# A change to a kernel

A Trainium2 kernel in raw Bass. Each change is traced through the code before it is run; then its result is given, and at the end why.

## The inputs

From the reference program:

~~~python
kernel_name = 'mk_sandwich_d1_jaxref_r4_a9b903'
_drawn_inputs = setup_inputs
def setup_inputs(seed: int=0):
    np.random.seed(seed)
    _w = jnp.asarray
    def _L0_attn_setup():
        import jax, jax.numpy as jnp
        import numpy as np
        N_HEADS = 16
        WINDOW = 64
        GLOBAL_IDX = np.array([0])
        def _global_local_mask(seq_len):
            i = jnp.arange(seq_len)[:, None]
            j = jnp.arange(seq_len)[None, :]
            g = jnp.asarray(GLOBAL_IDX)
            row_global = jnp.isin(jnp.arange(seq_len), g)
            allowed = (jnp.abs(i - j) <= WINDOW) | row_global[:, None] | row_global[None, :]
            return allowed
        key = jax.random.key(seed)
        ks = jax.random.split(key, 9)
        B, S, D = (1, 512, 256)
        w = 0.02
        return {'x': jax.random.normal(ks[0], (B, S, D), jnp.float32), 'Wq': jax.random.normal(ks[1], (D, D), jnp.float32) * w, 'bq': jnp.zeros((D,), jnp.float32), 'Wk': jax.random.normal(ks[2], (D, D), jnp.float32) * w, 'bk': jnp.zeros((D,), jnp.float32), 'Wv': jax.random.normal(ks[3], (D, D), jnp.float32) * w, 'bv': jnp.zeros((D,), jnp.float32), 'Wo': jax.random.normal(ks[4], (D, D), jnp.float32) * w, 'bo': jnp.zeros((D,), jnp.float32)}
    _L0_attn_in = _L0_attn_setup()
    def _L0_ffn_setup():
        import jax, jax.numpy as jnp
        import numpy as np
        B, N, D = (4, 512, 256)
        SPARSITY = 0.01
        key = jax.random.key(seed)
        k1, k2, k3 = jax.random.split(key, 3)
        x = jax.random.normal(k1, (B, N, D), dtype=jnp.float32)
        spatial = jax.random.normal(k2, (D, D), dtype=jnp.float32) * 0.02
        freq = jnp.fft.fft(spatial, axis=-1)
        k = int(D * SPARSITY)
        mag = jnp.abs(freq)
        kth = jax.lax.top_k(mag, k)[0][:, -1:]
        w_sparse = jnp.where(mag >= kth, freq, 0.0 + 0j)
        bias = jax.random.normal(k3, (D,), dtype=jnp.float32) * 0.01
        return {'x': x, 'w_freq_real': jnp.real(w_sparse).astype(jnp.float32), 'w_freq_imag': jnp.imag(w_sparse).astype(jnp.float32), 'bias': bias}
    _L0_ffn_in = _L0_ffn_setup()
    _d = {'L0_attn_x': _L0_attn_in['x'], 'L0_attn_Wq': _L0_attn_in['Wq'], 'L0_attn_bq': _L0_attn_in['bq'], 'L0_attn_Wk': _L0_attn_in['Wk'], 'L0_attn_bk': _L0_attn_in['bk'], 'L0_attn_Wv': _L0_attn_in['Wv'], 'L0_attn_bv': _L0_attn_in['bv'], 'L0_attn_Wo': _L0_attn_in['Wo'], 'L0_attn_bo': _L0_attn_in['bo'], 'L0_ffn_w_freq_real': _L0_ffn_in['w_freq_real'], 'L0_ffn_w_freq_imag': _L0_ffn_in['w_freq_imag'], 'L0_ffn_bias': _L0_ffn_in['bias']}
    _x0 = _d['L0_attn_x']
    _d['L0_attn_x'] = jax.random.normal(jax.random.fold_in(jax.random.key(seed), 1), (1, 4096, 256), dtype=_x0.dtype)
    del _x0
    return _d
def setup_inputs(seed=0):
    import zlib
    import numpy as np
    out = dict(_drawn_inputs(seed))
    spreads = {'L0_attn_bq': (0.0, 0.8),
     'L0_attn_bk': (0.0, 0.8),
     'L0_attn_bv': (0.0, 0.1),
     'L0_attn_bo': (0.0, 0.1)}
    factors = {'L0_attn_Wq': 7.05, 'L0_attn_Wk': 6.71, 'L0_ffn_bias': 7.063}
    for name, (base, spread) in spreads.items():
        noise = np.random.default_rng([zlib.crc32(name.encode()), seed]).standard_normal(out[name].shape)
        drawn = base * np.exp(spread * noise) if base else spread * noise
        out[name] = jnp.asarray(drawn.astype(out[name].dtype))
    for name, factor in factors.items():
        out[name] = (out[name] * factor).astype(out[name].dtype)
    return out
~~~

## The kernel

This version passes the check below. Parts that the changes do not touch are left out, as marked.

~~~python
from contextlib import ExitStack
import numpy as np
import concourse.bass as bass
from concourse import mybir
F32 = mybir.dt.float32
BF16 = mybir.dt.bfloat16
ALU = mybir.AluOpType
ACT = mybir.ActivationFunctionType
AX = mybir.AxisListType
S, D, H = 4096, 256, 16
DH = D // H
DV = DH + 1
WIN = 64
P = 128
EPS = 1e-5
NEG = -1e30
SCALE = DH ** -0.5
DC = D // P
NT = S // P
SP_ = S + 2 * WIN
C1 = 512
N1 = S // C1
B1 = C1 // P
C2 = 256
NF = S // C2
BF = C2 // P
KF = C2 + 2 * WIN
RING = 4
BODY = RING * BF
LEAD = 4
AW = 3 * WIN
NG = 4
QPARTS = (0, 0, 0, 1, 1, 2)
KPARTS = (0, 1, 2, 0, 1, 0)
R_PROD = 16 * len(QPARTS)
R_PAD = R_PROD
R_MAX = R_PROD + 1
K_MAXPASS = R_PAD + 1
K_PROB = R_MAX + 2
S_PV = 2
S_OV = NG + 1
S_T1 = NG + S_PV
S_DIV = 7
S_T2 = 8
S_WO = 9
S_ST1 = 10
S_RT1 = 11
S_Z1 = 12
S_X1 = 13
S_ST2 = 14
S_RT2 = 15
S_H2 = 16
S_T3 = 17
S_FF = 18
S_ST3 = 21
S_RT3 = 22
S_Z3 = 24
S_RES = 25
S_OUT = 26
def build(nc, x, Wq, bq, Wk, bk, Wv, bv, Wo, bo, w_re, w_im, ff_bias, ident_d, mask_d, krows_d,
          cos_d, sin_d, out):
    q_parts = nc.dram_tensor("q_parts", [3, D, S], BF16, kind="Internal").ap()
    k_parts = nc.dram_tensor("k_parts", [3, D, SP_], BF16, kind="Internal").ap()
    krows_b = nc.dram_tensor("krows_b", [3, SP_], BF16, kind="Internal").ap()
    v_rows = nc.dram_tensor("v_rows", [SP_, H * DV], F32, kind="Internal").ap()
    ctx = ExitStack()
    with ctx:
        def sb(name, shape, dt=F32):
            return ctx.enter_context(nc.sbuf_tensor(name, shape, dt))
        def sem(name):
            return ctx.enter_context(nc.semaphore(name))
        ident = sb("ident", [P, P])
        ident_b = sb("ident_b", [P, P], BF16)
        mask_f = sb("mask_f", [P, 4 * WIN])
        mask_b = sb("mask_b", [P, 4 * WIN], BF16)
        wq, wk, wv, wo = (sb(n, [P, DC, D]) for n in ("wq", "wk", "wv", "wo"))
        mff = sb("mff", [P, DC, D])
        bqk = sb("bqk", [P, 2, DC])
        bv_all, bo_all, bf_all = (sb(n, [P, D]) for n in ("bv_all", "bo_all", "bf_all"))
        minus_half = sb("minus_half", [P, B1])
        psA = ctx.enter_context(nc.psum_tensor("psA", [P, 2, 512], F32))
        psB = [ctx.enter_context(nc.psum_tensor(f"psB{i}", [P, 512], F32)) for i in range(2)]
        psV = ctx.enter_context(nc.psum_tensor("psV", [P, 512], F32))
        psT = ctx.enter_context(nc.psum_tensor("psT", [P, 512], F32))
        psX = ctx.enter_context(nc.psum_tensor("psX", [P, 512], F32))
        psY = ctx.enter_context(nc.psum_tensor("psY", [P, 512], F32))
        s0 = sb("s0", [P, NT + 1, H])
        b = dict(locals())
        stage0(nc, b)
        with ExitStack() as own:
            stage1(nc, own, b)
        with ExitStack() as own:
            stage2(nc, own, b)
        with ExitStack() as own:
            stage3(nc, own, b)
def stage0(nc, b):
    with ExitStack() as own:
        def sb(name, shape):
            return own.enter_context(nc.sbuf_tensor(name, shape, F32))
        wre, wim, cosm, sinm = (sb(n, [P, DC, D]) for n in ("wre", "wim", "cosm", "sinm"))
        nsin = sb("nsin", [P, DC, D])
        grT, giT = sb("grT", [P, DC, D]), sb("giT", [P, DC, D])
        zb = own.enter_context(nc.sbuf_tensor("zb", [P, 3 * DC * WIN], BF16))
        zf = sb("zf", [WIN, H * DV])
        krows = sb("krows", [3, SP_])
        krows_h = own.enter_context(nc.sbuf_tensor("krows_h", [3, SP_], BF16))
        weights_in, consts_in = (own.enter_context(nc.semaphore(n)) for n in ("weights_in", "consts_in"))
        pads_out, zeros_set, const_set, nsin_set, g_done, g_copied, m_done, m_set = (
            own.enter_context(nc.semaphore(n)) for n in (
                "pads_out", "zeros_set", "const_set", "nsin_set", "g_done", "g_copied", "m_done", "m_set"))
        block = own.enter_context(nc.Block())
        rows = "(c p) n -> p c n"
        @block.sync
        def _(sp):
            for dst, src in ((wre, b["w_re"]), (wim, b["w_im"]), (cosm, b["cos_d"]), (sinm, b["sin_d"])):
                sp.dma_start(dst[:, :, :], src.rearrange(rows, p=P)).then_inc(weights_in, 16)
            sp.dma_start(b["ident"][:, :], b["ident_d"]).then_inc(consts_in, 16)
            sp.dma_start(krows[:, :], b["krows_d"]).then_inc(consts_in, 16)
            for i in range(2):
                sp.dma_start(b["mask_f"][:, i * 2 * WIN:(i + 1) * 2 * WIN], b["mask_d"]).then_inc(consts_in, 16)
            for i, src in enumerate((b["bq"], b["bk"])):
                for c in range(DC):
                    sp.dma_start(b["bqk"][:, i, c:c + 1], src[c * P:(c + 1) * P].rearrange("(p a) -> p a", a=1))\
                        .then_inc(consts_in, 16)
            for dst, src in ((b["wq"], b["Wq"]), (b["wk"], b["Wk"]), (b["wv"], b["Wv"]), (b["wo"], b["Wo"])):
                sp.dma_start(dst[:, :, :], src.rearrange(rows, p=P)).then_inc(consts_in, 16)
            for dst, src in ((b["bv_all"], b["bv"]), (b["bo_all"], b["bo"]), (b["bf_all"], b["ff_bias"])):
                sp.dma_start(dst[:, :], src.rearrange("(a n) -> a n", a=1).broadcast_to([P, D])).then_inc(consts_in, 16)
            sp.wait_ge(zeros_set, 2)
            for at in (0, WIN + S):
                sp.dma_start(b["k_parts"][:, :, at:at + WIN].rearrange("t (c p) n -> p (t c) n", p=P),
                             zb[:, :].rearrange("p (t n) -> p t n", n=WIN)).then_inc(pads_out, 16)
                sp.dma_start(b["v_rows"][at:at + WIN, :], zf[:, :]).then_inc(pads_out, 16)
            sp.wait_ge(nsin_set, 5)
# ... lines 135 to 138 left out
        def _(pool):
            nc.gpsimd.memset(b["minus_half"][:, :], -0.5).then_inc(const_set, 1)
            pool.wait_ge(const_set, 1)
# ... lines 142 to 161 left out
        def _(pe):
            pe.wait_ge(weights_in, 16 * 4)
            pe.wait_ge(nsin_set, 1)
            for ps, terms in ((b["psB"][0], ((wre, cosm), (wim, sinm))), (b["psB"][1], ((wim, cosm), (wre, nsin)))):
                for o in range(DC):
                    for i, (w, f) in enumerate(terms):
                        for c in range(DC):
                            mm = nc.tensor.matmul(ps[:, o * D:(o + 1) * D], w[:, c, o * P:(o + 1) * P], f[:, c, :],
                                                  start=(i + c == 0), stop=(i == 1 and c == DC - 1))
                mm.then_inc(g_done, 1)
            pe.wait_ge(g_copied, 2)
            for o in range(DC):
                for i, (g, f) in enumerate(((grT, cosm), (giT, nsin))):
                    for c in range(DC):
                        mm = nc.tensor.matmul(b["psT"][:, o * D:(o + 1) * D], g[:, c, o * P:(o + 1) * P], f[:, c, :],
                                              start=(i + c == 0), stop=(i == 1 and c == DC - 1))
            mm.then_inc(m_done, 1)
def stage1(nc, own, b):
    def sb(name, shape, dt=F32):
        return own.enter_context(nc.sbuf_tensor(name, shape, dt))
# ... lines 182 to 193 left out
    CREDIT = {"h_done": 2, "turned": 2, "hT_copied": 1, "part1_done": 2, "left_done": 2,
              "part3_done": 4, "v_done": 4, "v_copied": 2}
    s = {n: own.enter_context(nc.semaphore(n)) for n in (
        "stats_done", "aggr_done", "var_done", "rstd_done", "h_done", "turned", "hT_copied", "qk_done",
        "v_done", "part1_done", "left_done", "part2_done", "part3_done", "v_copied", "ones_set", "passed")}
    x_in = [own.enter_context(nc.semaphore(f"x_in{i}")) for i in range(2)]
    qk_out = [own.enter_context(nc.semaphore(f"qk_out{i}")) for i in range(4)]
    v_out = [own.enter_context(nc.semaphore(f"v_out{i}")) for i in range(2)]
# ... lines 202 to 204 left out
    PAIRS = N1 // 2
    def after(eng, name, n):
        eng.wait_ge(s[name], n + CREDIT.get(name, 0))
    def apart(eng):
        eng.sem_inc(s["passed"], 1)
    def chunks(eng, body):
        with eng.Fori(0, PAIRS - 1) as i:
            for par in range(2):
                body(i * 2 + par, par, i, False)
        for par in range(2):
            body(N1 - 2 + par, par, PAIRS - 1, True)
# ... lines 216 to 223 left out
        def load(c, par):
            after(sp, "h_done", c - 1)
            sp.dma_start(xc[:, par, :, :],
                         b["x"][0, bass.ds(c * C1, C1), :].rearrange("(j p) d -> p j d", p=P)).then_inc(x_in[par], 16)
        def body(c, par, use, last):
            if not last:
                load(c + 2, par)
            for w, (dst, pad) in enumerate(((b["q_parts"], 0), (b["k_parts"], WIN))):
                after(sp, "part3_done", c * 2 + w + 1)
                for t in range(3):
                    sp.dma_start(dst[t, :, bass.ds(c * C1 + pad, C1)].rearrange("(o p) n -> p o n", p=P),
                                 part[:, par, w, t, :, :]).then_inc(qk_out[2 * par + w], 16)
            after(sp, "v_copied", c * 2 + 2)
            sp.dma_start(b["v_rows"][bass.ds(c * C1 + WIN, C1), :].rearrange("(j p) n -> p j n", p=P),
                         vrow[:, par, :, :, :].rearrange("p j h d -> p j (h d)")).then_inc(v_out[par], 16)
        load(0, 0)
        load(1, 1)
        chunks(sp, body)
        for w in range(2):
            sp.wait_ge(v_out[w], 16 * (PAIRS + 1))
        for w in range(4):
            sp.wait_ge(qk_out[w], 48 * (PAIRS + 1))
    @block.vector
    def _(dve):
        ones = vrow[:, :, :, :, DH:DV].rearrange("p a j h d -> p (a j h) d")
        nc.vector.memset(ones, 1.0).then_inc(s["ones_set"], 1)
        for j in range(2):
            nc.vector.tensor_copy(bv2[:, j, :], b["bv_all"][:, :]).then_inc(s["ones_set"], 1)
        dve.wait_ge(s["ones_set"], 3)
        def norm(c, par, use):
            dve.wait_ge(x_in[par], use * 16 + 16)
            for j in range(B1):
                nc.vector.bn_stats(st1[:, j, :], xc[:, par, j, :]).then_inc(s["stats_done"], 1)
            for j in range(B1):
                after(dve, "stats_done", c * B1 + j + 1)
                apart(dve)
                nc.vector.bn_aggr(mv1[:, j, :], st1[:, j, :]).then_inc(s["aggr_done"], 1)
            after(dve, "aggr_done", c * B1 + B1)
            nc.vector.tensor_scalar(ve1[:, :], mv1[:, :, 1], EPS, None, ALU.add).then_inc(s["var_done"], 1)
            after(dve, "rstd_done", c + 1)
            after(dve, "turned", c - 1)
            for j in range(B1):
                op = nc.vector.tensor_scalar(hc[:, par, j, :], xc[:, par, j, :], mv1[:, j, 0:1], rs1[:, j:j + 1],
                                             ALU.subtract, ALU.mult)
            op.then_inc(s["h_done"], 1)
            after(dve, "h_done", c + 1)
        def body(c, par, use, last):
            if not (last and par == 1):
                norm(c + 1, 1 - par, use + par)
            for w in range(2):
                after(dve, "part1_done", c * 2 + w + 1)
                after(dve, "part3_done", c * 2 + w - 3)
                nc.vector.tensor_tensor(left[:, par, w], full[:, w], part[:, par, w, 0], ALU.subtract)\
                    .then_inc(s["left_done"], 1)
                after(dve, "left_done", c * 2 + w + 1)
                nc.vector.tensor_copy(part[:, par, w, 1], left[:, par, w]).then_inc(s["part2_done"], 1)
            dve.wait_ge(v_out[par], 16 * use + 16)
            for half in range(2):
                after(dve, "v_done", c * 2 + half + 1)
                nc.vector.tensor_tensor(
                    vrow[:, par, 2 * half:2 * half + 2, :, 0:DH].rearrange("p j h d -> p (j h) d"),
                    psVV[half][:, :].rearrange("p (g d) -> p g d", d=DH),
                    bv2[:, :, :].rearrange("p j (h d) -> p (j h) d", d=DH), ALU.add).then_inc(s["v_copied"], 1)
        norm(0, 0, 0)
        chunks(dve, body)
    @block.gpsimd
    def _(pool):
        def rstd(c):
            after(pool, "var_done", c + 1)
            nc.gpsimd.tensor_tensor(rs1[:, :], ve1[:, :], b["minus_half"][:, :], ALU.pow).then_inc(s["rstd_done"], 1)
        def body(c, par, use, last):
            if not (last and par == 1):
                rstd(c + 1)
            for w in range(2):
                after(pool, "part2_done", c * 2 + w + 1)
                nc.gpsimd.tensor_tensor(part[:, par, w, 2], left[:, par, w], part[:, par, w, 1], ALU.subtract)\
                    .then_inc(s["part3_done"], 1)
        rstd(0)
        chunks(pool, body)
    @block.scalar
    def _(act):
        def hT_copy(c, par):
            after(act, "turned", c + 1)
            after(act, "v_done", c * 2 - 2)
            nc.scalar.copy(hT[:, par, :, :], b["psA"][:, :, :]).then_inc(s["hT_copied"], 1)
        def body(c, par, use, last):
            if not (last and par == 1):
                hT_copy(c + 1, 1 - par)
            for w in range(2):
                act.wait_ge(s["qk_done"], c * 2 + w + 1)
                after(act, "left_done", c * 2 + w - 1)
                act.wait_ge(qk_out[2 * par + w], 48 * use + 48)
                for o in range(DC):
                    for dst in (full[:, w, o, :], part[:, par, w, 0, o, :]):
                        op = nc.scalar.activation(dst, psQK[w][o][:, :], ACT.Identity, bias=b["bqk"][:, w, o:o + 1],
                                                  scale=(SCALE, 1.0)[w])
                op.then_inc(s["part1_done"], 1)
        hT_copy(0, 0)
        chunks(act, body)
    @block.tensor
    def _(pe):
        def turn(c, par):
            after(pe, "h_done", c + 1)
            after(pe, "hT_copied", c)
            for j in range(B1):
                for d in range(DC):
                    op = nc.tensor.transpose(b["psA"][:, d, j * P:(j + 1) * P], hc[:, par, j, d * P:(d + 1) * P],
                                             b["ident"][:, :])
            op.then_inc(s["turned"], 1)
        def body(c, par, use, last):
            if not (last and par == 1):
                turn(c + 1, 1 - par)
            after(pe, "hT_copied", c + 1)
            for w, weight in enumerate((b["wq"], b["wk"])):
                after(pe, "part1_done", c * 2 + w - 1)
                for o in range(DC):
                    for d in range(DC):
                        op = nc.tensor.matmul(psQK[w][o][:, :], weight[:, d, o * P:(o + 1) * P], hT[:, par, d, :],
                                              start=(d == 0), stop=(d == DC - 1))
                op.then_inc(s["qk_done"], 1)
            for half in range(2):
                after(pe, "v_copied", c * 2 + half - 1)
                for j in range(2):
                    t = half * 2 + j
                    for d in range(DC):
                        op = nc.tensor.matmul(psVV[half][:, j * D:(j + 1) * D], hT[:, par, d, t * P:(t + 1) * P],
                                              b["wv"][:, d, :], start=(d == 0), stop=(d == DC - 1))
                op.then_inc(s["v_done"], 1)
        turn(0, 0)
        chunks(pe, body)
def stage2(nc, own, b):
    def sb(name, shape, dt=F32):
        return own.enter_context(nc.sbuf_tensor(name, shape, dt))
    q_st = sb("q_st", [P, RING, H, C2], BF16)
    k_st = sb("k_st", [P, RING, H, KF], BF16)
    v_st = sb("v_st", [P, RING, BF + 1, H, DV])
    k0 = sb("k0", [P, H], BF16)
    q0 = sb("q0", [P, H], BF16)
    v0_all = sb("v0_all", [P, H, DV])
    nmax = sb("nmax", [P, 2, BF, H])
    gsc = sb("gsc", [P, 2, BF, H])
    ngsc = sb("ngsc", [P, BF, H])
    nshift = sb("nshift", [P, BF, H])
    hilo = sb("hilo", [P, 2, BF, 2, H], BF16)
    shift = sb("shift", [P, BF, H])
    earg = sb("earg", [P, 2, BF, H])
    eglob = sb("eglob", [P, RING, BF, H])
    shiftT = sb("shiftT", [2 * H, 2, C2], BF16)
    prob = sb("prob", [P, NG, 4, 2, P])
    gpart = sb("gpart", [P, 2, H, DV])
    oslot = sb("oslot", [P, NG, P])
    osum = sb("osum", [P, 2, H, DV])
    rden = sb("rden", [P, 2, H])
    on = sb("on", [P, 2, D])
    oT = sb("oT", [P, DC, P])
    att = sb("att", [P, 2, D])
    z1 = sb("z1", [P, 2, D])
    xin = sb("xin", [P, 4, D])
    x1 = sb("x1", [P, 4, D])
    h2 = sb("h2", [P, 2, D])
    h2T = sb("h2T", [P, DC, P])
    yff = sb("yff", [P, 2, D])
    z3 = sb("z3", [P, 2, D])
    res = sb("res", [P, 2, D])
    st = sb("st", [P, 3, 2, 6])
    mv = sb("mv", [P, 3, 2, 2])
    ve = sb("ve", [P, 3, 2])
    rs = sb("rs", [P, 3, 2])
    CREDIT = {"a_read": 2, "exp_done": 2, "pv_done": 4, "ov_done": 1, "t1_done": 1, "osum_done": 2,
              "e2_done": 1, "e3_done": 3, "wo_done": 1, "ff_done": 1, "att_read": 1, "ff_read": 3,
              "eg_done": 2, "gp_done": 8}
    s = {n: own.enter_context(nc.semaphore(n)) for n in (
        "a_done",
        "a_read",
        "shift_step",
        "shT_done",
        "eg_done",
        "b_done",
        "exp_done",
        "sel_done",
        "pv_done",
        "ov_done",
        "t1_done",
        "gp_done",
        "osum_done",
        "rden_done", "on_done",
        "t2_done",
        "e2_done",
        "wo_done",
        "att_read",
        "x1_done",
        "t3_done",
        "e3_done",
        "ff_done",
        "ff_read",
        "res_done",
        "first_rows", "cleared", "passed")}
    for n in ("stat_done", "aggr_done", "var_done", "rstd_done", "z_done"):
        for which in range(3):
            s[n, which] = own.enter_context(nc.semaphore(f"{n}{which}"))
    frame_in = [own.enter_context(nc.semaphore(f"frame_in{i}")) for i in range(RING)]
    v_in = [own.enter_context(nc.semaphore(f"v_in{i}")) for i in range(RING)]
    x_in = [own.enter_context(nc.semaphore(f"xblock_in{i}")) for i in range(4)]
    shift_in = [own.enter_context(nc.semaphore(f"shift_in{i}")) for i in range(2)]
    out_st = [own.enter_context(nc.semaphore(f"out_st{i}")) for i in range(2)]
    v0_in = own.enter_context(nc.semaphore("v0_in"))
    FRAME_DMAS = len(QPARTS) + len(KPARTS) + 1
    block = own.enter_context(nc.Block())
    BODIES = NT // BODY
    SLOTS = NG * BODY
    def after(eng, name, n):
        eng.wait_ge(s[name], n + CREDIT.get(name, 0))
    def apart(eng):
        eng.sem_inc(s["passed"], 1)
    def bodies(eng, step):
        for slot in range(SLOTS):
            step(slot, 0, True, False)
        with eng.Fori(1, BODIES - 1) as i:
            for slot in range(SLOTS):
                step(slot, i, False, False)
        for slot in range(SLOTS + S_OUT + 1 - NG):
            step(slot, BODIES - 1, False, True)
    def main(slot):
        return divmod(slot, NG) if slot < SLOTS else None
    def at(slot, offset, first):
        k, rest = divmod(slot - offset, NG)
        return k if rest == 0 and k < BODY and (k >= 0 or not first) else None
    def before(k, mine, other, last):
        n = (NG * k + mine - other) // NG + 1
        return min(n, BODY) if last else n
    def ahead(k, last):
        return not last or k + LEAD < BODY
    @block.sync
    def _(sp):
        for name, n in CREDIT.items():
            sp.sem_inc(s[name], n)
        for i in range(2):
            sp.sem_inc(shift_in[i], 32)
            sp.sem_inc(out_st[i], 16)
        def load_frame(f, r):
            for i, t in enumerate(QPARTS):
                sp.dma_start(q_st[16 * i:16 * i + 16, r, :, :],
                             b["q_parts"][t, :, bass.ds(f * C2, C2)].rearrange("(h d) n -> d h n", d=DH))\
                    .then_inc(frame_in[r], 16)
            for i, t in enumerate(KPARTS):
                sp.dma_start(k_st[16 * i:16 * i + 16, r, :, :],
                             b["k_parts"][t, :, bass.ds(f * C2, KF)].rearrange("(h d) n -> d h n", d=DH))\
                    .then_inc(frame_in[r], 16)
            sp.dma_start(k_st[R_PAD:R_MAX + 2, r, :, :],
                         b["krows_b"][:, bass.ds(f * C2, KF)].rearrange("r (a n) -> r a n", a=1)
                         .broadcast_to([3, H, KF])).then_inc(frame_in[r], 16)
        def load_v(f, r):
            sp.dma_start(v_st[:, r, :, :, :].rearrange("p t h d -> p t (h d)"),
                         b["v_rows"][bass.ds(f * C2, (BF + 1) * P), :].rearrange("(t p) n -> p t n", p=P))\
                .then_inc(v_in[r], 16)
        def load_x(n, k):
            sp.dma_start(xin[:, k % 4, :], b["x"][0, bass.ds(n * P, P), :]).then_inc(x_in[k % 4], 16)
        def place_shifts(i, kf):
            after(sp, "shT_done", i * RING + kf + 1)
            for part in range(2):
                sp.dma_start(q_st[R_MAX + part:R_MAX + part + 1, kf % RING, :, :],
                             shiftT[part * H:part * H + H, kf % 2, :]).then_inc(shift_in[kf % 2], 16)
        def step(slot, i, first, last):
            base = i * BODY
            if main(slot):
                k, g = main(slot)
                if k % 2 == 0 and g == 2:
                    if ahead(k, last) or k == LEAD:
                        place_shifts(i, (k + LEAD) // BF - 1)
            k = at(slot, S_OV + 1, first)
            if k is not None and k % BF == BF - 1 and (not last or k < 0):
                after(sp, "b_done", 8 * (base + k) + 8)
                load_frame((i + 1) * RING + k // BF, k // BF % RING)
                after(sp, "pv_done", 4 * (base + k) + 4)
                load_v((i + 1) * RING + k // BF, k // BF % RING)
            k = at(slot, S_X1 + 1, first)
            if k is not None and (not last or k + 4 < BODY):
                after(sp, "x1_done", base + k + 1)
                load_x(base + k + 4, k)
            k = at(slot, S_OUT, first)
            if k is not None:
                after(sp, "res_done", base + k + 1)
# ... lines 506 to 520 left out
    def _(pe):
        def maxima(i, km, u):
# ... lines 523 to 539 left out
            if u == 0:
# ... lines 541 to 543 left out
                op = query0(r, j)
            if u == 5 and km % BF == 0 and km > 0:
                op = turn_shifts(i, km)
            op.then_inc(s["a_done"], 1)
        def query0(r, j):
            for h in range(H):
                op = nc.tensor.matmul(b["psA"][:, 0, 2 * AW + H + h:2 * AW + H + h + 1],
                                      k_st[0:R_PROD, r, h, j * P:j * P + P], q0[0:R_PROD, h:h + 1],
                                      start=True, stop=True)
            return op
        def turn_shifts(i, km):
            kf = km // BF - 1
            after(pe, "shift_step", 6 * (i * RING + kf) + 4)
            for j in range(BF):
                op = nc.tensor.transpose(
                    b["psA"][0:2 * H, 1, 2 * AW + j * WIN:2 * AW + (j + 1) * WIN].bitcast(BF16),
                    hilo[:, kf % 2, j, :, :].rearrange("p a h -> p (a h)"), b["ident_b"][:, :])
            return op
        def scores(n, k, u):
            r, j = k // BF % RING, k % BF
            after(pe, "exp_done", 8 * n + u - 1)
            for hh in range(2):
                for t in range(2):
                    c = (hh * 2 + t) * P
                    op = nc.tensor.matmul(b["psB"][u % 2][:, c:c + P],
                                          k_st[0:K_PROB, r, 2 * u + hh, (j + t) * P:(j + t + 1) * P],
                                          q_st[0:K_PROB, r, 2 * u + hh, j * P:j * P + P], start=True, stop=True)
            op.then_inc(s["b_done"], 1)
        def values(n, k, g):
            r, j = k // BF % RING, k % BF
            after(pe, "sel_done", 8 * n + 2 * g + 2)
            if g == 0:
                after(pe, "ov_done", n)
            for t in range(2):
                for hq in range(4):
                    op = nc.tensor.matmul(b["psV"][32 * hq:32 * hq + DV, g * P:g * P + P], v_st[:, r, j + t, 4 * g + hq, :],
                                          prob[:, g, hq, t, :], start=(t == 0), stop=(t == 1), skip_group_check=True)
            op.then_inc(s["pv_done"], 1)
        def step(slot, i, first, last):
            base = i * BODY
            if main(slot):
                k, g = main(slot)
                n = base + k
                if ahead(k, last):
                    maxima(i, k + LEAD, 2 * g)
                elif k == LEAD and g == 0:
                    after(pe, "a_read", 8 * NT)
                    query0(RING - 1, BF).then_inc(s["a_done"], 1)
                elif k == LEAD and g == 2:
                    after(pe, "a_read", 8 * NT + 1)
                    turn_shifts(i, k + LEAD).then_inc(s["a_done"], 1)
                if g == 0 and k % BF == 0:
                    pe.wait_ge(shift_in[k // BF % 2], (i * (RING // 2) + k // BF // 2 + 2) * 32)
                    pe.wait_ge(v_in[k // BF], 16 * (i + 1))
# ... lines 598 to 600 left out
                scores(n, k, 2 * g + 1)
            if slot - S_PV < SLOTS and not (first and slot < S_PV):
                k, g = divmod(slot - S_PV, NG)
                values(base + k, k, g)
            if (k := at(slot, S_T3, first)) is not None:
                n = base + k
                after(pe, ("z_done", 1), n + 1)
                after(pe, "e3_done", n)
                after(pe, "e2_done", base + before(k, S_T3, S_T2, last))
                for c in range(DC):
                    op = nc.tensor.transpose(b["psX"][:, D + c * P:D + c * P + P], h2[:, k % 2, c * P:c * P + P], b["ident"][:, :])
                op.then_inc(s["t3_done"], 1)
            if (k := at(slot, S_FF, first)) is not None:
                n = base + k
                after(pe, "e3_done", n + 1)
                after(pe, "ff_read", n)
                after(pe, "att_read", base + before(k, S_FF, S_WO, last))
                for c in range(DC):
                    op = nc.tensor.matmul(b["psY"][:, D:2 * D], h2T[:, c, :], b["mff"][:, c, :], start=(c == 0), stop=(c == DC - 1))
                op.then_inc(s["ff_done"], 1)
            if (k := at(slot, S_T1, first)) is not None:
                n = base + k
                after(pe, "ov_done", n + 1)
                after(pe, "osum_done", n)
                for g in range(NG):
                    op = nc.tensor.transpose(b["psT"][:, g * P:g * P + P], oslot[:, g, :], b["ident"][:, :])
                op.then_inc(s["t1_done"], 1)
            if (k := at(slot, S_T2, first)) is not None:
                n = base + k
                after(pe, "on_done", n + 1)
                after(pe, "e2_done", n)
                after(pe, "e3_done", base + before(k, S_T2, S_T3, last))
                for c in range(DC):
                    op = nc.tensor.transpose(b["psX"][:, c * P:c * P + P], on[:, k % 2, c * P:c * P + P], b["ident"][:, :])
                op.then_inc(s["t2_done"], 1)
            if (k := at(slot, S_WO, first)) is not None:
                n = base + k
                after(pe, "e2_done", n + 1)
                after(pe, "att_read", n)
                after(pe, "ff_read", base + before(k, S_WO, S_FF, last))
                for c in range(DC):
                    op = nc.tensor.matmul(b["psY"][:, 0:D], oT[:, c, :], b["wo"][:, c, :], start=(c == 0), stop=(c == DC - 1))
                op.then_inc(s["wo_done"], 1)
        for m in range(LEAD):
            for u in range(2 * NG):
                maxima(0, m, u)
        bodies(pe, step)
    @block.vector
    def _(dve):
        def take_maxima(i, km, u):
            m, j, fp, bank = i * BODY + km, km % BF, km // BF % 2, u % 2
            after(dve, "a_done", 8 * m + u + 1)
            if u == 0:
                nc.vector.tensor_copy(gsc[:, fp, j, :], b["psA"][:, 0, 2 * AW:2 * AW + H])
                take_query0(m)
            if u == 5 and km % BF == 0 and km > 0:
                copy_shifts(i, km)
            nc.vector.tensor_reduce(out=nmax[:, fp, j, 2 * u:2 * u + 2],
                                    in_=b["psA"][:, bank, 0:2 * AW].rearrange("p (h k) -> p h k", h=2),
                                    axis=AX.X, op=ALU.max, negate=True).then_inc(s["a_read"], 1)
        def take_query0(m):
            return nc.vector.tensor_copy(b["s0"][:, bass.ds(m, 1), :].rearrange("p a h -> p (a h)"),
                                         b["psA"][:, 0, 2 * AW + H:2 * AW + 2 * H])
        def copy_shifts(i, km):
            kf = km // BF - 1
            dve.wait_ge(shift_in[kf % 2], (i * (RING // 2) + kf // 2 + 1) * 32)
            return nc.vector.tensor_copy(shiftT[:, kf % 2, :], b["psA"][0:2 * H, 1, 2 * AW:512].bitcast(BF16))\
                .then_inc(s["shT_done"], 1)
        def find_shifts(i, km):
            f, fp = i * RING + km // BF, km // BF % 2
            after(dve, "a_read", 8 * (i * BODY + km) + 8)
            nc.vector.tensor_scalar(ngsc[:, :, :], gsc[:, fp], -1.0, None, ALU.mult).then_inc(s["shift_step"], 1)
            after(dve, "shift_step", 6 * f + 1)
            nc.vector.tensor_tensor(nshift[:, :, :], nmax[:, fp], ngsc[:, :, :], ALU.min).then_inc(s["shift_step"], 1)
            after(dve, "shift_step", 6 * f + 2)
            nc.vector.tensor_copy(hilo[:, fp, :, 0, :], nshift[:, :, :]).then_inc(s["shift_step"], 1)
            after(dve, "shift_step", 6 * f + 3)
            nc.vector.tensor_tensor(hilo[:, fp, :, 1, :], nshift[:, :, :], hilo[:, fp, :, 0, :], ALU.subtract)\
                .then_inc(s["shift_step"], 1)
            after(dve, "shift_step", 6 * f + 4)
            nc.vector.tensor_tensor(shift[:, :, :], hilo[:, fp, :, 0, :], hilo[:, fp, :, 1, :], ALU.add)\
                .then_inc(s["shift_step"], 1)
            after(dve, "shift_step", 6 * f + 5)
            after(dve, "eg_done", f - 1)
            nc.vector.tensor_tensor(earg[:, fp], gsc[:, fp], shift[:, :, :], ALU.add).then_inc(s["shift_step"], 1)
        def statistics(*norms):
            for n, k, which, rows in norms:
                nc.vector.bn_stats(st[:, which, k % 2, :], rows).then_inc(s["stat_done", which], 1)
            for n, k, which, rows in norms:
                after(dve, ("stat_done", which), n + 1)
                apart(dve)
                nc.vector.bn_aggr(mv[:, which, k % 2, :], st[:, which, k % 2, :]).then_inc(s["aggr_done", which], 1)
            for n, k, which, rows in norms:
                after(dve, ("aggr_done", which), n + 1)
                nc.vector.tensor_scalar(ve[:, which, k % 2:k % 2 + 1], mv[:, which, k % 2, 1:2], EPS, None, ALU.add)\
                    .then_inc(s["var_done", which], 1)
        def normalise(n, k, which, dst, rows):
            p = k % 2
            after(dve, ("rstd_done", which), n + 1)
            nc.vector.tensor_scalar(dst, rows, mv[:, which, p, 0:1], rs[:, which, p:p + 1], ALU.subtract, ALU.mult)\
                .then_inc(s["z_done", which], 1)
        def step(slot, i, first, last):
            base = i * BODY
            if main(slot):
                k, g = main(slot)
                if ahead(k, last):
                    take_maxima(i, k + LEAD, 2 * g)
                    take_maxima(i, k + LEAD, 2 * g + 1)
                elif k == LEAD and g == 0:
                    after(dve, "a_done", 8 * NT + 1)
                    take_query0(NT).then_inc(s["a_read"], 1)
                elif k == LEAD and g == 2:
                    after(dve, "a_done", 8 * NT + 2)
                    copy_shifts(i, k + LEAD)
                if g == 0 and (k - 1 + LEAD) % BF == BF - 1 and not (first and k == 0) and (k == 0 or ahead(k - 1, last)):
                    find_shifts(i, k - 1 + LEAD)
            if (k := at(slot, S_DIV, first)) is not None:
                n, p = base + k, k % 2
                after(dve, "t1_done", n + 1)
                after(dve, "gp_done", n + 1)
                nc.vector.tensor_tensor(osum[:, p], b["psT"][:, :].rearrange("p (h d) -> p h d", h=H)[:, :, 0:DV],
                                        gpart[:, p], ALU.add).then_inc(s["osum_done"], 1)
                after(dve, "osum_done", n + 1)
                nc.vector.reciprocal(rden[:, p, :], osum[:, p, :, DH]).then_inc(s["rden_done"], 1)
                after(dve, "rden_done", n + 1)
                nc.vector.tensor_tensor(on[:, p, :].rearrange("p (h d) -> p h d", h=H), osum[:, p, :, 0:DH],
                                        rden[:, p, :].rearrange("p (h a) -> p h a", a=1).broadcast_to([P, H, DH]),
                                        ALU.mult).then_inc(s["on_done"], 1)
            norms = []
            if (k := at(slot, S_ST3, first)) is not None:
                n, p = base + k, k % 2
                after(dve, "ff_done", n + 1)
                nc.vector.tensor_tensor(yff[:, p, :], b["psY"][:, D:2 * D], b["bf_all"][:, :], ALU.add).then_inc(s["ff_read"], 1)
                norms.append((n, k, 2, yff[:, p, :]))
            if (k := at(slot, S_ST1, first)) is not None:
                n, p = base + k, k % 2
                after(dve, "wo_done", n + 1)
                nc.vector.tensor_tensor(att[:, p, :], b["psY"][:, 0:D], b["bo_all"][:, :], ALU.add).then_inc(s["att_read"], 1)
                norms.append((n, k, 0, att[:, p, :]))
            if (k := at(slot, S_ST2, first)) is not None:
                after(dve, "x1_done", base + k + 1)
                norms.insert(0, (base + k, k, 1, x1[:, k % 4, :]))
            for n, k, which, rows in norms:
                if which != 1:
                    after(dve, ("att_read", "", "ff_read")[which], n + 1)
            if norms:
                statistics(*norms)
            if (k := at(slot, S_Z1, first)) is not None:
                normalise(base + k, k, 0, z1[:, k % 2, :], att[:, k % 2, :])
            if (k := at(slot, S_H2, first)) is not None:
                normalise(base + k, k, 1, h2[:, k % 2, :], x1[:, k % 4, :])
            if (k := at(slot, S_Z3, first)) is not None:
                normalise(base + k, k, 2, z3[:, k % 2, :], yff[:, k % 2, :])
        nc.vector.memset(q_st[R_PROD:P, :, :, :].rearrange("p r h n -> p (r h n)"), 1.0).then_inc(s["cleared"], 1)
        nc.vector.memset(b["psV"][:, :], 0.0)
        dve.wait_ge(frame_in[0], 16 * FRAME_DMAS)
        nc.vector.tensor_copy(k0[0:R_PROD, :], k_st[0:R_PROD, 0, :, WIN]).then_inc(s["first_rows"], 1)
        nc.vector.tensor_copy(q0[0:R_PROD, :], q_st[0:R_PROD, 0, :, 0]).then_inc(s["first_rows"], 1)
        for m in range(LEAD):
            for u in range(2 * NG):
                take_maxima(0, m, u)
            if m % BF == BF - 1:
                find_shifts(0, m)
        bodies(dve, step)
    @block.scalar
    def _(act):
        def key0(f, kf):
            after(act, "shift_step", 6 * f + 6)
            after(act, "gp_done", 2 * f - 6)
            nc.scalar.activation(eglob[:, kf % RING], earg[:, kf % 2], ACT.Exp).then_inc(s["eg_done"], 1)
        def step(slot, i, first, last):
            base = i * BODY
            if main(slot):
                k, g = main(slot)
                n = base + k
                for u in (2 * g, 2 * g + 1):
                    act.wait_ge(s["b_done"], 8 * n + u + 1)
                    if u % 2 == 0:
                        after(act, "pv_done", 4 * n + g - 3)
                    nc.scalar.activation(prob[:, g, 2 * (u % 2):2 * (u % 2) + 2, :, :].rearrange("p h t n -> p (h t n)"),
                                         b["psB"][u % 2][:, :], ACT.Exp).then_inc(s["exp_done"], 1)
            if (k := at(slot, S_OV, first)) is not None and k % BF == BF - 1 and (k < 0 or ahead(k, last)):
                key0(i * RING + (k + LEAD) // BF, (k + LEAD) // BF)
            if (k := at(slot, S_OV, first)) is not None:
                n = base + k
                after(act, "pv_done", 4 * n + 4)
                after(act, "t1_done", n)
                nc.scalar.copy(oslot[:, :, :].rearrange("p g n -> p (g n)"), b["psV"][:, :]).then_inc(s["ov_done"], 1)
            if (k := at(slot, S_T3, first)) is not None:
                n = base + k
                after(act, "t3_done", n + 1)
                after(act, "ff_done", n)
                nc.scalar.copy(h2T[:, :, :].rearrange("p c n -> p (c n)"), b["psX"][:, D:2 * D]).then_inc(s["e3_done"], 1)
            if (k := at(slot, S_T2, first)) is not None:
                n = base + k
                after(act, "t2_done", n + 1)
                after(act, "wo_done", n)
                nc.scalar.copy(oT[:, :, :].rearrange("p c n -> p (c n)"), b["psX"][:, 0:D]).then_inc(s["e2_done"], 1)
        for f in range(LEAD // BF):
            key0(f, f)
        bodies(act, step)
    @block.gpsimd
    def _(pool):
        def rstd(k, i, which):
            n, p = i * BODY + k, k % 2
            after(pool, ("var_done", which), n + 1)
            nc.gpsimd.tensor_tensor(rs[:, which, p:p + 1], ve[:, which, p:p + 1], b["minus_half"][:, 0:1], ALU.pow)\
                .then_inc(s["rstd_done", which], 1)
        def step(slot, i, first, last):
            base = i * BODY
            for which, offset in enumerate((S_RT1, S_RT2, S_RT3)):
                if (k := at(slot, offset, first)) is not None:
                    rstd(k, i, which)
            if (k := at(slot, S_X1, first)) is not None:
                n, p = base + k, k % 2
                pool.wait_ge(x_in[k % 4], (i * 2 + k // 4 + 1) * 16)
                after(pool, ("z_done", 0), n + 1)
                nc.gpsimd.tensor_tensor(x1[:, k % 4, :], z1[:, p, :], xin[:, k % 4, :], ALU.add).then_inc(s["x1_done"], 1)
            if (k := at(slot, S_RES, first)) is not None:
                n, p = base + k, k % 2
                after(pool, ("z_done", 2), n + 1)
                pool.wait_ge(out_st[p], (i * (BODY // 2) + k // 2 + 1) * 16)
                nc.gpsimd.tensor_tensor(res[:, p, :], z3[:, p, :], x1[:, k % 4, :], ALU.add).then_inc(s["res_done"], 1)
            if (k := at(slot, S_T1, first)) is not None:
                n, p = base + k, k % 2
                after(pool, "eg_done", i * RING + k // BF + 1)
                after(pool, "osum_done", n - 1)
                nc.gpsimd.tensor_tensor(
                    gpart[:, p], v0_all[:, :, :],
                    eglob[:, k // BF % RING, k % BF, :].rearrange("p (h a) -> p h a", a=1).broadcast_to([P, H, DV]),
                    ALU.mult).then_inc(s["gp_done"], 1)
            if main(slot):
                k, g = main(slot)
# ... lines 834 to 844 left out
def stage3(nc, own, b):
    def sb(name, shape, dt=F32):
        return own.enter_context(nc.sbuf_tensor(name, shape, dt))
# ... lines 848 to 861 left out
    s = {n: own.enter_context(nc.semaphore(n)) for n in (
# ... lines 863 to 866 left out
    def _(sp):
        sp.dma_start(v_all[:, :, :], b["v_rows"].rearrange("(t p) n -> p t n", p=P)).then_inc(s["v_all_in"], 16)
        sp.dma_start(xrow[:, :], b["x"][0, 0:1, :]).then_inc(s["xrow_in"], 16)
        sp.wait_ge(s["row_done"], 3)
        sp.dma_start(b["out"][0, 0:1, :], row[0:1, 5, :]).then_inc(s["row_st"], 16)
        sp.wait_ge(s["row_st"], 16)
    @block.gpsimd
    def _(pool):
        pool.wait_ge(s["max_done"], 1)
        nc.gpsimd.partition_all_reduce(all_max[:, :], tile_max[:, :], P, bass.bass_isa.ReduceOp.max)\
            .then_inc(s["all_max_done"], 1)
        for which in range(3):
            pool.wait_ge(s["var0_done"], which + 1)
            nc.gpsimd.tensor_tensor(rs[0:1, which:which + 1], ve[0:1, which:which + 1], b["minus_half"][0:1, 0:1],
                                    ALU.pow).then_inc(s["rstd0_done"], 1)
    @block.scalar
    def _(act):
        act.wait_ge(s["less_done"], 1)
        nc.scalar.activation(e0[:, :, :], b["s0"][:, :, :], ACT.Exp).then_inc(s["e0_done"], 1)
# ... lines 886 to 910 left out
        def then(op):
            done[0] += 1
            op.then_inc(s["step0"], 1)
            dve.wait_ge(s["step0"], done[0])
        def norm(which, dst, rows, tells=None):
            then(nc.vector.bn_stats(st[0:1, which, :], rows))
            then(nc.vector.bn_aggr(mv[0:1, which, :], st[0:1, which, :]))
            nc.vector.tensor_scalar(ve[0:1, which:which + 1], mv[0:1, which, 1:2], EPS, None, ALU.add)\
                .then_inc(s["var0_done"], 1)
            dve.wait_ge(s["rstd0_done"], which + 1)
            op = nc.vector.tensor_scalar(dst, rows, mv[0:1, which, 0:1], rs[0:1, which:which + 1],
                                         ALU.subtract, ALU.mult)
            if tells:
                op.then_inc(tells, 1)
            else:
                then(op)
# ... lines 927 to 958 left out
_INS = ["L0_attn_x", "L0_attn_Wq", "L0_attn_bq", "L0_attn_Wk", "L0_attn_bk", "L0_attn_Wv", "L0_attn_bv",
# ... lines 960 to 973 left out
def kernel(**inputs):
# ... lines 975 to 978 left out
    for name, a in [(n, inputs[n]) for n in _INS] + list(constants().items()):
        a = np.ascontiguousarray(a)
        arrays[f"in_{name}"] = a
        args.append(nc.dram_tensor(f"in_{name}", a.shape, mybir.dt.from_np(a.dtype), kind="ExternalInput").ap())
    out = nc.dram_tensor("out", (1, S, D), F32, kind="ExternalOutput").ap()
# ... lines 984 to 987 left out
~~~

## The check

Each version is built for the chip and then run in the instruction-level simulator with its race detector on. The run must end, and the outputs must be finite and agree with the reference within bounds. A version can fail by a data race, a semaphore race, a deadlock, NaN or inf, wrong values, a read of memory that it has not written, or a refusal by the build. The simulator fills memory that was never written with NaN and refuses most reads of bytes that still belong to an earlier tile.

## Change 1, to the kernel above

~~~diff
--- before.py
+++ after.py
@@ -39,7 +39,7 @@
 K_PROB = R_MAX + 2
 S_PV = 2
 S_OV = NG + 1
-S_T1 = NG + S_PV
+S_T1 = 6
 S_DIV = 7
 S_T2 = 8
 S_WO = 9
@@ -49,14 +49,14 @@
 S_X1 = 13
 S_ST2 = 14
 S_RT2 = 15
-S_H2 = 16
-S_T3 = 17
-S_FF = 18
-S_ST3 = 21
+S_H2 = 17
+S_T3 = 18
+S_FF = 19
+S_ST3 = 20
 S_RT3 = 22
-S_Z3 = 24
-S_RES = 25
-S_OUT = 26
+S_Z3 = 25
+S_RES = 26
+S_OUT = 27
 def build(nc, x, Wq, bq, Wk, bk, Wv, bv, Wo, bo, w_re, w_im, ff_bias, ident_d, mask_d, krows_d,
           cos_d, sin_d, out):
     q_parts = nc.dram_tensor("q_parts", [3, D, S], BF16, kind="Internal").ap()
@@ -307,8 +307,6 @@
             after(act, "v_done", c * 2 - 2)
             nc.scalar.copy(hT[:, par, :, :], b["psA"][:, :, :]).then_inc(s["hT_copied"], 1)
         def body(c, par, use, last):
-            if not (last and par == 1):
-                hT_copy(c + 1, 1 - par)
             for w in range(2):
                 act.wait_ge(s["qk_done"], c * 2 + w + 1)
                 after(act, "left_done", c * 2 + w - 1)
@@ -318,6 +316,8 @@
                         op = nc.scalar.activation(dst, psQK[w][o][:, :], ACT.Identity, bias=b["bqk"][:, w, o:o + 1],
                                                   scale=(SCALE, 1.0)[w])
                 op.then_inc(s["part1_done"], 1)
+            if not (last and par == 1):
+                hT_copy(c + 1, 1 - par)
         hT_copy(0, 0)
         chunks(act, body)
     @block.tensor
@@ -331,8 +331,6 @@
                                              b["ident"][:, :])
             op.then_inc(s["turned"], 1)
         def body(c, par, use, last):
-            if not (last and par == 1):
-                turn(c + 1, 1 - par)
             after(pe, "hT_copied", c + 1)
             for w, weight in enumerate((b["wq"], b["wk"])):
                 after(pe, "part1_done", c * 2 + w - 1)
@@ -341,6 +339,8 @@
                         op = nc.tensor.matmul(psQK[w][o][:, :], weight[:, d, o * P:(o + 1) * P], hT[:, par, d, :],
                                               start=(d == 0), stop=(d == DC - 1))
                 op.then_inc(s["qk_done"], 1)
+            if not (last and par == 1):
+                turn(c + 1, 1 - par)
             for half in range(2):
                 after(pe, "v_copied", c * 2 + half - 1)
                 for j in range(2):
@@ -391,7 +391,7 @@
     rs = sb("rs", [P, 3, 2])
     CREDIT = {"a_read": 2, "exp_done": 2, "pv_done": 4, "ov_done": 1, "t1_done": 1, "osum_done": 2,
               "e2_done": 1, "e3_done": 3, "wo_done": 1, "ff_done": 1, "att_read": 1, "ff_read": 3,
-              "eg_done": 2, "gp_done": 8}
+              "eg_done": 2, "gp_done": 8, ("z_done", 0): 2, ("z_done", 1): 2, ("z_done", 2): 2}
     s = {n: own.enter_context(nc.semaphore(n)) for n in (
         "a_done",
         "a_read",
@@ -730,15 +730,18 @@
             if (k := at(slot, S_ST3, first)) is not None:
                 n, p = base + k, k % 2
                 after(dve, "ff_done", n + 1)
+                after(dve, ("z_done", 2), n - 1)
                 nc.vector.tensor_tensor(yff[:, p, :], b["psY"][:, D:2 * D], b["bf_all"][:, :], ALU.add).then_inc(s["ff_read"], 1)
                 norms.append((n, k, 2, yff[:, p, :]))
             if (k := at(slot, S_ST1, first)) is not None:
                 n, p = base + k, k % 2
                 after(dve, "wo_done", n + 1)
+                after(dve, ("z_done", 0), n - 1)
                 nc.vector.tensor_tensor(att[:, p, :], b["psY"][:, 0:D], b["bo_all"][:, :], ALU.add).then_inc(s["att_read"], 1)
                 norms.append((n, k, 0, att[:, p, :]))
             if (k := at(slot, S_ST2, first)) is not None:
                 after(dve, "x1_done", base + k + 1)
+                after(dve, ("z_done", 1), base + k - 1)
                 norms.insert(0, (base + k, k, 1, x1[:, k % 4, :]))
             for n, k, which, rows in norms:
                 if which != 1:
~~~

### Trace

**Step 1. The diff, hunk by hunk.**
- Constants: `S_T1` is written as 6 (`NG + S_PV` = 4 + 2, the same value). `S_H2` 16→17, `S_T3` 17→18, `S_FF` 18→19, `S_ST3` 21→20, `S_Z3` 24→25, `S_RES` 25→26, `S_OUT` 26→27. Touched: h2, h2T, yff, z3, res, x1, and banks psX and psY.
- stage1 scalar: `hT_copy(c + 1, 1 - par)` moves behind the four activation pairs of chunk c. Touched: psA, hT.
- stage1 tensor: `turn(c + 1, 1 - par)` moves between the q/k matmuls and the v matmuls. Touched: psA, hc.
- CREDIT gains 2 for each `("z_done", which)`.
- DVE step gains three waits on z_done, at ST3, ST1 and ST2.

**Step 2. Can the stage1 order close a cycle?**
PE body(0) now runs: wait hT_copied 1 (+1), q/k(0), turn(1), v(0). turn(1) waits `after(pe, "h_done", c + 1)`, the norm of chunk 1, which DVE runs at the head of its body 0. That norm needs pool's rstd(1), at the head of pool body 0, and turned count 0. None of these needs v(0).

ACT body(0): qk_done 1 and 2, then hT_copy(1), which needs turned 2 from turn(1). PE then needs hT_copied for q/k(1).

A middle trip, c=4: DVE norm(5) follows DVE body(3), which needs v(3). On PE v(3) follows turn(4), which needs norm(4), at the head of DVE body(3). Each need points backwards. At c=7 both `if not (last and par == 1)` guards skip together. No cycle forms.

**Step 3. Are psA, hT and hc still guarded in stage1?**
turn(c+1) writes psA under `after(pe, "hT_copied", c)`, called with c+1, so hT_copy(0..c) is complete. hT_copy(c+1) writes hT[1-par], whose last user is chunk c-1. Its wait `after(act, "v_done", c * 2 - 2)` with c+1 demands 2c real increments, so both v halves of c-1 are done, and with them the earlier q/k matmuls, since the Trainium skill says matmuls complete in program order.

hc[1-par]: norm(c+1) waits for c real turns, which covers turn(c-1). psQK[w] is rewritten only after part1 of the previous chunk, through `part1_done`. The aliases of psQK lie in lines 202 to 204, left out; their guards are unchanged. These close by counts.

**Step 4. Do the z_done credits stay consistent?**
SP does `sp.sem_inc(s[name], n)` for every CREDIT item, and the tuple keys are entered in s before the block. All printed z_done users go through `after`, which adds CREDIT.get: T3, X1, RES and the three new waits. X1 for n=0 waits for 3 = 2 credits + 1 real.

Could a wait be met without the credit? DVE's first wait at ST1 is n=0: -1 + 2 = 1, before any z_done increment, so the credit has arrived before DVE first increments. ST2 and ST3 do the same for their own semaphores, ahead of H2 and Z3. Later counts are ordered.

**Step 5. Can DVE wait for its own future?**
ST1(n), slot 4n+10, needs Z1(0..n-2); Z1(n-2) is at slot 4n+4. ST2(n), 4n+14, needs H2(n-2) at 4n+9. ST3(n), 4n+20, needs Z3(n-2) at 4n+17. All are earlier on the same queue. In a middle body with k=-5 and i=1 the value is 8-5-1+2=4, positive and legal.

**Step 6. The `before` counts.**
- T3 against T2: (4k+18-8)//4+1 = k+3. T2(k+2) is at slot 4k+16 and T2(k+3) at 4k+20. Correct.
- T2 against T3: -10//4 = -3, so k-2; T3(k-3) is at 4k+6 and T3(k-2) at 4k+10. Credit 3 gives 1 at k=0.
- FF against WO: k+3; WO(k+2) is at 4k+17, WO(k+3) at 4k+21.
- WO against FF: k-2; FF(k-3) is at 4k+7.

In the last body `min(n, BODY)` caps k=7 at 8. So neither PE write enters psX or psY while the other half is still being read.

**Step 7. Is h2 overwritten while T3 reads it?**
The old chain: H2(k+2) depended on WO(k+2) at slot 4k+17, and T3(k) stood in that same slot ahead of WO. Now T3(k) is at 4k+18, behind WO(k+2), so that chain is gone. Does another exist? H2(k+2) is at DVE slot 4k+25. DVE's ST3(k) at 4k+20 does `after(dve, "ff_done", n + 1)`; FF(k) on PE follows T3(k). DVE is FIFO and stands behind that wait. This also holds in the tail: k=5, H2(7) at 45, ST3(5) at 40. The suspicion closes on that line.

**Step 8. yff, statistics, z3, x1, res.**
- yff[p]: written 4k+20, read by Z3 at 4k+25, rewritten at 4k+28 behind the new z_done wait. bn_stats waits ff_read n+1 plus 3.
- ve[2]: RT3(k) at 4k+22 reads it; Z3(k) waits rstd_done before the rewrite at 4k+28. rs[2] is rewritten by RT3(k+2), which needs var_done issued after Z3(k).
- z3[p]: Z3(k+2) at 4k+33 waits rstd_done from RT3(k+2), Pool slot 4k+30, behind RES(k) at 4k+26. RES(k) and RT3(k+2) are on one queue, in unchanged relative order.
- x1[k%4]: X1(k+4) at 4k+29 needs Z1(k+4), DVE slot 4k+28, behind H2(k) at 4k+17. Pool's own RES(k) at 4k+26 comes before RT1(k+4) at Pool slot 4k+27, for whose `rstd_done` Z1(k+4) waits.
- res[p]: guarded by out_st as before.

**Step 9. Deadlock in stage2.**
H2 waits Pool slot 15; T3 (PE 18) waits DVE 17; ACT's h2T copy (18) follows PE's T3; FF (19) waits ACT 18; ST3 (20) waits PE 19; RT3 (22) waits DVE 20; Z3 (25) waits Pool 22; RES (26) waits DVE 25; OUT (27) waits Pool 26. WO(k+3) at PE 4k+21 waits ff_read from ST3(k) at DVE 4k+20. At slot 4k+20 DVE's maxima wait only for PE's maxima of that slot. Every edge points to an earlier slot or to a statement earlier in the same slot.

RES now shares mod 2 with RT3 and T1 on Pool; RES(k) waits DVE 4k+25, already behind. Tail: slots 0..55, and OUT(7) is at 28+27=55, so it is stored. The Pool selection lines and SP's end are partly left out.

**Step 10. Weighing.**
No fault remains. The riskiest new access is H2's rewrite of h2 after T3 slid behind WO; `after(dve, "ff_done", n + 1)` at ST3 closes it. Next is the z_done credit, closed by the first wait of 1. The forecast is a pass.

Verdict before the run: it passes the check (chance of passing: 89 in 100).

### Result

The version passed the check.

## Why change 1 passed

A near version failed with a data race:

~~~text
RaceCondition: Single-core race (core 0)
WRITE(yff) without proper synchronization with prior op READ(yff) which is DVE instruction #1140, but this WRITE is only synchronized with DVE instructions through #1139.
Prior Instruction I-8158 : DVE TensorScalarPtr wait:S[rstd_done2]>=30 out=[dt.float32@z3_set+256:[[512, 128], [1, 256]]] in=[dt.float32@yff_set+256:[[512, 128], [1, 256]], dt.float32@mv_set+10:[[12, 128], [1, 1]], dt.float32@rs_set+5:[[6, 128], [1, 1]]] op0=AluOpType.subtract reverse0=False op1=AluOpType.mult reverse1=False apply_transpose=False is_tensor_scalar_addr=False is_scalar_tensor_tensor=False is_tensor_tensor_scan=False negate_second_output=False  update:S[z_done2]++1
[cut]
~~~

From that version to this one:

~~~diff
--- before.py
+++ after.py
@@ -392,5 +392,5 @@
     CREDIT = {"a_read": 2, "exp_done": 2, "pv_done": 4, "ov_done": 1, "t1_done": 1, "osum_done": 2,
               "e2_done": 1, "e3_done": 3, "wo_done": 1, "ff_done": 1, "att_read": 1, "ff_read": 3,
-              "eg_done": 2, "gp_done": 8}
+              "eg_done": 2, "gp_done": 8, ("z_done", 0): 2, ("z_done", 1): 2, ("z_done", 2): 2}
     s = {n: own.enter_context(nc.semaphore(n)) for n in (
         "a_done",
@@ -731,4 +731,5 @@
                 n, p = base + k, k % 2
                 after(dve, "ff_done", n + 1)
+                after(dve, ("z_done", 2), n - 1)
                 nc.vector.tensor_tensor(yff[:, p, :], b["psY"][:, D:2 * D], b["bf_all"][:, :], ALU.add).then_inc(s["ff_read"], 1)
                 norms.append((n, k, 2, yff[:, p, :]))
@@ -736,8 +737,10 @@
                 n, p = base + k, k % 2
                 after(dve, "wo_done", n + 1)
+                after(dve, ("z_done", 0), n - 1)
                 nc.vector.tensor_tensor(att[:, p, :], b["psY"][:, 0:D], b["bo_all"][:, :], ALU.add).then_inc(s["att_read"], 1)
                 norms.append((n, k, 0, att[:, p, :]))
             if (k := at(slot, S_ST2, first)) is not None:
                 after(dve, "x1_done", base + k + 1)
+                after(dve, ("z_done", 1), base + k - 1)
                 norms.insert(0, (base + k, k, 1, x1[:, k % 4, :]))
             for n, k, which, rows in norms:
~~~

The fragile access is the rewrite of `yff[:, p, :]` at S_ST3 while `normalise(base + k, k, 2, ...)` of two blocks earlier may still read it. The message's `wait:S[rstd_done2]>=30` makes the reader block n = 29, k = 5 of the last body, and offset 256 is p = 1; the unnamed write is then likely that of n = 31.

In the tail Z3(5) falls in slot 20 + 25 = 45 and the write of k = 7 in slot 28 + 20 = 48. Its `ff_done` goes back through FF(7) and T3(7) to H2(7), also slot 45 and coded just before Z3. That likely is #1139, with Z3 as #1140: synchronised up to H2, one instruction short. No maxima remain there to lend a wait.

With S_ST3 = 21 and S_Z3 = 24, the write of k = 6 (slot 45) came after Z3(5) (slot 44), and its statistics waited for `ff_read`, an increment by a later DVE instruction. Now k = 6 writes in slot 44, before Z3(5).

`after(dve, ("z_done", 2), n - 1)` restores the order: for n = 31 it waits for 30 + 2 = 32, hence 30 real Z3 completions, n = 29 included. The credit of 2 keeps n = 0 at 1. The deciding rule, that DVE issue order alone does not order this pair, comes from the message.

On a chip. No chip run of this version is shown, and a pass in the simulator leaves that open.

The trace in hindsight. The forecast was right. Step 8 decided it in one clause: yff is "rewritten at 4k+28 behind the new z_done wait". It did not show that without this wait the last body has no other order, and step 10 ranked h2 as the riskiest access instead; the run places the danger at yff. Step 4's credit and step 5's order of waits hold on recount. The pass settles, for the simulator, the aliases of step 3 and the left-out selection and SP lines of step 9.

To carry over. When stage offsets of a software pipeline are swapped, recheck each reused buffer in the drain, where other stages no longer lend their waits: a later write on the same engine needs a completion wait that reaches the last reader itself, not the instruction before it, or an explicit drain instruction behind that reader.
